# A change to a kernel

A Trainium2 kernel in raw Bass. Each change is traced through the code before it is run; then its result is given, and at the end why.

## The inputs

The reference program's inputs, by name, type and shape:

~~~text
L0_attn_x: float32 [8, 512, 128]
L0_attn_ln0_g: float32 [128]
L0_attn_ln0_b: float32 [128]
L0_attn_ln1_g: float32 [128]
L0_attn_ln1_b: float32 [128]
L0_attn_time_decay: float32 [128]
L0_attn_time_first: float32 [128]
L0_attn_tm_k: float32 [128]
L0_attn_tm_v: float32 [128]
L0_attn_tm_r: float32 [128]
L0_attn_Wk: float32 [128, 128]
L0_attn_Wv: float32 [128, 128]
L0_attn_Wr: float32 [128, 128]
L0_attn_Wo: float32 [128, 128]
L0_attn_cm_k: float32 [128]
L0_attn_cm_r: float32 [128]
L0_attn_Wck: float32 [128, 512]
L0_attn_Wcv: float32 [512, 128]
L0_attn_Wcr: float32 [128, 128]
L0_ffn_ln1_g: float32 [128]
L0_ffn_ln1_b: float32 [128]
L0_ffn_ln2_g: float32 [128]
L0_ffn_ln2_b: float32 [128]
L0_ffn_Wq: float32 [128, 128]
L0_ffn_Wk: float32 [128, 128]
L0_ffn_Wv: float32 [128, 128]
L0_ffn_Wo: float32 [128, 128]
L0_ffn_Wg: float32 [128, 8]
L0_ffn_W1: float32 [8, 128, 512]
L0_ffn_b1: float32 [8, 512]
L0_ffn_W2: float32 [8, 512, 128]
L0_ffn_b2: float32 [8, 128]
~~~

## The kernel

This version passes the check below. Parts that the changes do not touch are left out, as marked.

~~~python
from contextlib import ExitStack
import concourse.bass as bass
from concourse import mybir
F32 = mybir.dt.float32
F32R = mybir.dt.float32r
U32 = mybir.dt.uint32
ALU = mybir.AluOpType
ACT = mybir.ActivationFunctionType
AX_X = mybir.AxisListType.X
P = 128
EPS = 1e-5
VEC = ["L0_attn_ln0_g", "L0_attn_ln0_b", "L0_attn_ln1_g", "L0_attn_ln1_b", "L0_attn_time_decay",
       "L0_attn_time_first", "L0_attn_tm_k", "L0_attn_tm_v", "L0_attn_tm_r", "L0_attn_cm_k",
       "L0_attn_cm_r", "L0_ffn_ln1_g", "L0_ffn_ln1_b", "L0_ffn_ln2_g", "L0_ffn_ln2_b"]
SQUARE = ["L0_attn_Wk", "L0_attn_Wv", "L0_attn_Wr", "L0_attn_Wo", "L0_attn_Wcr",
# ... lines 16 to 18 left out
        self.sem, self.per, self.start = handle, per, start
    def at(self, b, k):
        return b * self.per + (k + self.start)
    def due(self, b, k):
        return not isinstance(b, int) or self.at(b, k) > self.start
class Chain:
    def __init__(self, engine, handle, per):
        self.engine, self.sem, self.per = engine, handle, per
    def begin(self, b, k=0):
        self.b, self.k = b, k
    def step(self, instruction):
        self.k += 1
        instruction.then_inc(self.sem, 1)
    def wait(self):
        self.engine.wait_ge(self.sem, self.b * self.per + self.k)
    def link(self, instruction):
        self.step(instruction)
        self.wait()
    def end(self):
        assert self.k == self.per, (self.sem, self.k, self.per)
def build(nc, t, out):
    x = t["L0_attn_x"]
    B, T, C = x.shape
    NT = T // P
    F = t["L0_attn_Wck"].shape[1]
    NF = F // P
    E = t["L0_ffn_Wg"].shape[1]
    H, DH = 16, C // 16
    G = 4
    NG = H // G
    HW = P // G
    RS = 3 * DH
    RM = RS + 2
# ... lines 52 to 54 left out
    with ExitStack() as ctx:
        def sb(name, shape, dt=F32):
            return ctx.enter_context(nc.sbuf_tensor(name, shape, dt))
        def bank(name, shape):
            return ctx.enter_context(nc.psum_tensor(name, shape, F32))
        def sig(name, per=1, start=0):
            return Signal(ctx.enter_context(nc.semaphore(name)), per, start)
        def sem(name):
            return ctx.enter_context(nc.semaphore(name))
        sq = {n: sb(n, [P, C]) for n in SQUARE}
        wck = sb("wck", [P, F])
        wcv = sb("wcv", [P, NF, C])
        wg = sb("wg", [P, E])
        b2 = sb("b2", [E, C])
        w1h = sb("w1h", [P, E, F], F32R)
        w1l = sb("w1l", [P, E, F], F32R)
        w2 = sb("w2", [P, E, NF, C])
        NV = len(VEC)
        rows = sb("rows", [NV + E * NF, P])
        cols = sb("cols", [P, NV + E * NF])
        ident = sb("ident", [P, P])
        half = sb("half", [P, NT])
# ... lines 77 to 83 stand in the diff
        col = {n: cols[:, i:i + 1] for i, n in enumerate(VEC)}
        X = sb("X", [P, NT, C])
        Z0 = sb("Z0", [P, NT, C])
        ZA = sb("ZA", [P, NT, C])
# ... lines 88 to 92 left out
        K = sb("K", [P, T])
        V = sb("V", [P, T])
        R = sb("R", [P, T])
# ... lines 96 to 106 left out
        KK = EE
# ... lines 108 to 110 left out
        HT = sb("HT", [P, T])
        QA = sb("QA", [P, NT, H, HW])
        KA = sb("KA", [P, NT, H, HW])
        VA = sb("VA", [P, NT, H, HW])
        KT = sb("KT", [P, NG, T], F32R)
        Q1 = sb("Q1", [P, NG, T], F32R)
# ... lines 117 to 122 left out
        NM = sb("NM", [P, NT, H])
        Q2 = sb("Q2", [P, 2, T], F32R)
        PT = sb("PT", [P, 2 * G, T])
        CT = sb("CT", [P, T])
        RD = sb("RD", [P, NT, G])
        CX = sb("CX", [P, NT, H, DH])
        Z1b = sb("Z1b", [P, NT, C])
        CXT = sb("CXT", [P, T])
        Y3 = sb("Y3", [P, NT, C])
        XZ = sb("XZ", [P, NT, C])
        RES = sb("RES", [P, NT, C])
        ZM = sb("ZM", [P, NT, C])
        MT = sb("MT", [P, T])
        MH = sb("MH", [P, T], F32R)
        ML = sb("ML", [P, T], F32R)
        H1 = sb("H1", [P, 2, NF, T])
# ... lines 139 to 142 left out
        EX = sb("EX", [P, NT, E])
        PR = sb("PR", [P, NT, E])
# ... lines 145 to 149 left out
        g1 = sb("g1", [P, NT])
        g2 = sb("g2", [P, NT])
        WT = sb("WT", [P, NT, E])
        WTT = CXT[0:E, :]
        psA = bank("psA", [P, T])
        psS = bank("psS", [P, 2, T])
        psT = bank("psT", [P, 2, T])
        psV = bank("psV", [P, T])
        psH = bank("psH", [P, T])
        psY = bank("psY", [P, T])
# ... lines 160 to 164 left out
        s_const = sem("s_const")
        s_colT = sem("s_colT")
        s_cols = sem("s_cols")
# ... lines 168 to 175 stand in the diff
                if isinstance(b, int) and b == 0:
                    return HEAD_USES.index(name)
                return b * len(USES) + (len(HEAD_USES) - len(USES) + USES.index(name))
            at = USES.index(name)
            if isinstance(b, int) and b == B - 1:
                at -= sum(u in HEAD_USES for u in USES[:at])
            return b * len(USES) + (len(HEAD_USES) + at)
        a_full = sem("a_full")
        a_taken = sem("a_taken")
# ... lines 185 to 203 left out
        hi_ready = sig("hi_ready", 2)
        hi_copied = sig("hi_copied", 2)
        NS, NX = NG * NT * G, NG * (NT * G + 1)
        s_full = sig("s_full", NS)
        s_taken = sig("s_taken", NS)
        t_full = sig("t_full", NX)
        t_taken = sig("t_taken", NX)
        m_ready = sig("m_ready", NG)
        v_full = sig("v_full", NG * NT)
        c_full = sig("c_full", NG)
# ... lines 214 to 227 stand in the diff
        ml_ready = sig("ml_ready")
        ex_ready = sig("ex_ready")
        wt_ready = sig("wt_ready")
        out_done = sig("out_done", 16, start=16)
        dve_h, dve_a, dve_c = sem("dve_h"), sem("dve_a"), sem("dve_c")
        dve_m, dve_x = sem("dve_m"), sem("dve_x")
        pool_h, pool_a, pool_c = sem("pool_h"), sem("pool_a"), sem("pool_c")
        def chunk(ap, c):
            return ap[:, c * P:(c + 1) * P]
        def heads(ap):
            return ap.rearrange("p (c h d) -> p c h d", h=H, d=DH)
        def tokens(ap):
            return ap.rearrange("p (c n) -> p c n", c=NT)
# ... lines 241 to 257 left out
        SLOTS, PER = 8 * NG, 8
        FIRST_HEAD = 20
        def extras(s, *parts):
            for b, table in parts:
                if b is not None:
                    for step in table.get(s, ()):
                        step(b)
        block = ctx.enter_context(nc.Block())
        @block.sync
        def _(sp):
            for i, n in enumerate(VEC):
                sp.dma_start(rows[i:i + 1, :], t[n].rearrange("(a n) -> a n", a=1)).then_inc(s_vec, 16)
            sp.dma_start(rows[NV:NV + E * NF, :],
                         t["L0_ffn_b1"].rearrange("e (c p) -> (e c) p", p=P)).then_inc(s_vec, 16)
            def load(b):
                if x_used.due(b, 0):
# ... lines 274 to 280 stand in the diff
            for n in SQUARE:
                sp.dma_start(sq[n][:, :], t[n]).then_inc(s_sq, 16)
            sp.dma_start(wck[:, :], t["L0_attn_Wck"]).then_inc(s_sq, 16)
            sp.dma_start(wcv[:, :, :], t["L0_attn_Wcv"].rearrange("(c p) n -> p c n", p=P)).then_inc(s_sq, 16)
            sp.dma_start(wg[:, :], t["L0_ffn_Wg"]).then_inc(s_sq, 16)
            sp.dma_start(b2[:, :], t["L0_ffn_b2"]).then_inc(s_sq, 16)
            sp.dma_start(w1, t["L0_ffn_W1"].rearrange("e p f -> p e f")).then_inc(s_w1, 16)
            sp.dma_start(w2[:, :, :, :], t["L0_ffn_W2"].rearrange("e (c p) n -> p e c n", p=P)).then_inc(s_w2, 16)
# ... lines 289 to 298 left out
        def _(pool):
# ... lines 300 to 343 left out
                shift(b, "ZA").then_inc(hd_ready.sem, 1)
# ... lines 345 to 348 left out
            def side(b):
                pool.wait_ge(exps_ready.sem, exps_ready.at(b, 1))
                pool.tensor_tensor(N2[:, :], EE[:, 3, :], V[:, :], ALU.mult).then_inc(n2_ready.sem, 1)
            def norm_1(b):
# ... lines 353 to 356 left out
            def tail_shift(b):
                shift(b, "xc").then_inc(d_ready.sem, 1)
            def square(b):
                for f in range(NF):
                    pool.wait_ge(a_taken, use(b, f"kk{f}") + 1)
                    pool.tensor_tensor(KK[:, f, :], KK[:, f, :], KK[:, f, :], ALU.mult).then_inc(kk_ready.sem, 1)
            def norm_2(b):
                pool.wait_ge(a_stats.sem, a_stats.at(b, 2))
# ... lines 365 to 381 stand in the diff
                own_c.begin(b)
                pool.wait_ge(c_stats.sem, c_stats.at(b, 1))
                apart(pool)
# ... lines 385 to 396 stand in the diff
            over(pool, turn)
        @block.scalar
        def _(act):
            act.wait_ge(s_colT, 1)
            act.activation(cols[:, :], psA[:, 0:NV + E * NF], ACT.Copy).then_inc(s_cols, 1)
# ... lines 402 to 408 stand in the diff
                act.wait_ge(a_full, use(b, "ZA") + 1)
                affine(XA[:, 1:T + 1], psA[:, :], "L0_attn_ln0_g", "L0_attn_ln0_b").then_inc(a_taken, 1)
            def head_kv(b):
                act.wait_ge(a_full, use(b, "K") + 1)
                act.activation(K[:, :], psA[:, :], ACT.Copy).then_inc(a_taken, 1)
                act.wait_ge(a_full, use(b, "V") + 1)
                act.activation(V[:, :], psA[:, :], ACT.Copy).then_inc(a_taken, 1)
                act.wait_ge(a_full, use(b, "R") + 1)
                act.activation(R[:, :], psA[:, :], ACT.Tanh, scale=0.5).then_inc(a_taken, 1)
# ... lines 418 to 423 left out
            def relu(f):
                def step(b):
                    act.wait_ge(a_full, use(b, f"kk{f}") + 1)
                    act.activation(KK[:, f, :], psA[:, :], ACT.Relu).then_inc(a_taken, 1)
                return step
            def receptance(b):
                act.wait_ge(a_full, use(b, "rr") + 1)
                act.activation(RT[:, :, :], tokens(psA[:, :]), ACT.Tanh, scale=0.5).then_inc(a_taken, 1)
            def rows_2(b):
                act.wait_ge(a_full, use(b, "zh") + 1)
                affine(HT[:, :], psA[:, :], "L0_ffn_ln1_g", "L0_ffn_ln1_b").then_inc(a_taken, 1)
            def take_kt(g):
                def step(b):
                    act.wait_ge(a_full, use(b, f"kt{g}") + 1)
                    act.activation(KT[:, g, :], psA[:, :], ACT.Copy).then_inc(a_taken, 1)
                return step
            def take_v(b):
                if v_full.due(b, 0):
                    act.wait_ge(v_full.sem, v_full.at(b, 0))
                act.wait_ge(a_full, use(b, "v") + 1)
                act.activation(VA[:, :, :, 0:DH], heads(psA[:, :]), ACT.Copy).then_inc(a_taken, 1)
            def q2(b, g):
                n = g * (NT * G + 1)
                act.wait_ge(t_full.sem, t_full.at(b, n + 1))
                act.activation(Q2[:, g % 2, :], psT[:, n % 2, :], ACT.Copy).then_inc(t_taken.sem, 1)
            def exps(b, g, c):
                for j in range(G):
                    n = g * (NT * G + 1) + 1 + c * G + j
                    if j == 0:
                        if v_full.due(b, g * NT + c - 1):
                            act.wait_ge(v_full.sem, v_full.at(b, g * NT + c - 1))
                    act.wait_ge(t_full.sem, t_full.at(b, n + 1))
# ... lines 456 to 497 stand in the diff
            pe.wait_ge(s_ident, 2)
            pe.wait_ge(s_vec, N_VEC)
            pe.transpose(psA[:, 0:NV + E * NF], rows[:, :], ident[0:NV + E * NF, 0:NV + E * NF]).then_inc(s_colT, 1)
# ... lines 501 to 503 left out
            def transposes(dst, src):
                for c in range(NT):
                    last = pe.transpose(chunk(dst, c), src[:, c, :], ident[:, :])
                return last
            def to_tokens(dst, src, w):
                for c in range(NT):
                    last = pe.matmul(chunk(dst, c), chunk(src, c), w, start=True, stop=True)
                return last
# ... lines 512 to 529 left out
            def channel_mix_in(f):
                def step(b):
                    if f == 0:
                        pe.wait_ge(mix_ready.sem, mix_ready.at(b, 1))
                    pe.wait_ge(a_taken, use(b, f"kk{f}"))
                    pe.matmul(psA[:, :], chunk(wck, f), MK[:, :], start=True, stop=True).then_inc(a_full, 1)
                return step
            def receptance(b):
                pe.wait_ge(mix_ready.sem, mix_ready.at(b, 2))
                pe.wait_ge(a_taken, use(b, "rr"))
                to_tokens(psA, MR, sq["L0_attn_Wcr"][:, :]).then_inc(a_full, 1)
            def channel_mix_out():
                for c in range(NT):
                    for f in range(NF):
                        last = pe.matmul(chunk(psA, c), chunk(KK[:, f, :], c), wcv[:, f, :],
                                         start=(f == 0), stop=(f == NF - 1))
                return last
            def channel_mix(b):
                pe.wait_ge(kk_ready.sem, kk_ready.at(b, NF))
                pe.wait_ge(a_taken, use(b, "kv"))
                channel_mix_out().then_inc(a_full, 1)
            def rows_2(b):
# ... lines 552 to 583 stand in the diff
                if t_taken.due(b, n - 1):
# ... lines 585 to 600 stand in the diff
                    if cx_ready.due(b, g):
                        pe.wait_ge(cx_ready.sem, cx_ready.at(b, g))
                for j in range(G):
                    r = slice(j * HW, (j + 1) * HW)
                    last = pe.matmul(psV[r, :], VA[:, c, g * G + j, :], PT[:, (c % 2) * G + j, :],
                                     start=(c == 0), stop=(c == NT - 1))
                last.then_inc(v_full.sem, 1)
            def context(b, g):
                pe.wait_ge(ct_ready.sem, ct_ready.at(b, g + 1))
                for c in range(NT):
                    last = pe.transpose(chunk(psV, c), chunk(CT, c), ident[:, :])
# ... lines 612 to 634 stand in the diff
                for c in range(NT):
# ... lines 636 to 697 stand in the diff
            own_h = Chain(dve, dve_h, 3)
# ... lines 699 to 705 stand in the diff
            dve.wait_ge(s_wrow, 2)
            dve.tensor_scalar(wrow[:, :], wrow[:, :], wdec[:, 0:1], None, ALU.add).then_inc(s_wrow, 1)
            dve.wait_ge(s_wrow, 3)
            dve.wait_ge(s_const, N_CONST)
            dve.tensor_copy(idle_dve[:, :], half[:, 0:1]).then_inc(y_taken.sem, 1)
            def split_w1():
                dve.wait_ge(s_w1, 16)
                dve.tensor_copy(w1h[:, :, :], w1).then_inc(s_wrow, 1)
                dve.wait_ge(s_wrow, 4)
                dve.tensor_tensor(w1l[:, :, :], w1, w1h[:, :, :].bitcast(F32), ALU.subtract).then_inc(s_w1s, 1)
            def stats(own, src, st, mv):
                for c in range(NT):
                    last = dve.bn_stats(st[:, c, :], src[:, c, :])
# ... lines 719 to 721 left out
                for c in range(NT):
                    last = dve.bn_aggr(mv[:, c, :], st[:, c, :])
                return last
            def normed(dst, src, mv, rs):
                for c in range(NT):
                    last = dve.tensor_scalar(dst[:, c, :], src[:, c, :], mv[:, c, 0:1], rs[:, c:c + 1],
# ... lines 728 to 772 left out
            def stats_1(b):
# ... lines 774 to 777 left out
            def norm_1(b):
                dve.wait_ge(a_rstd.sem, a_rstd.at(b, 1))
                normed(ZA, Y1, mvA, rsA[:, 0, :]).then_inc(za_ready.sem, 1)
            def mixes(b):
# ... lines 782 to 784 left out
            def stats_2(b):
                dve.wait_ge(a_taken, use(b, "rr") + 1)
                own_a.link(dve.tensor_scalar(RT[:, :, :], RT[:, :, :], 0.5, 0.5, ALU.mult, ALU.add))
                dve.wait_ge(a_full, use(b, "kv") + 1)
                dve.tensor_tensor(RT[:, :, :], tokens(psA[:, :]), RT[:, :, :], ALU.mult).then_inc(a_taken, 1)
                own_a.link(dve.tensor_tensor(Y1[:, :, :], Y1[:, :, :], X[:, :, :], ALU.add))
                dve.wait_ge(a_taken, use(b, "kv") + 1)
                if kept.due(b, 0):
                    dve.wait_ge(kept.sem, kept.at(b, 0))
                dve.tensor_tensor(X1[:, :, :], RT[:, :, :], Y1[:, :, :], ALU.add).then_inc(x_used.sem, 1)
                dve.wait_ge(x_used.sem, x_used.at(b, 1))
                stats(own_a, X1, stA, mvA).then_inc(a_stats.sem, 1)
                own_a.end()
            def norm_2(b):
# ... lines 799 to 831 stand in the diff
            def context(b, g):
# ... lines 833 to 840 stand in the diff
                                  RD[:, :, :].unsqueeze(3).to_broadcast([P, NT, G, DH]), ALU.mult).then_inc(cx_ready.sem, 1)
                if g == NG - 1:
                    own_x.end()
# ... lines 844 to 854 stand in the diff
                normed(ZM, Y3, mvC, rsC[:, 0, :]).then_inc(zm_ready.sem, 1)
# ... lines 856 to 865 stand in the diff
                own_c.link(dve.reciprocal(g2[:, :], g1[:, :]))
                own_c.step(dve.tensor_tensor(PR[:, :, :], EX[:, :, :], bc(g2[:, :]), ALU.mult))
                own_c.wait()
                apart(dve)
                for c in range(NT):
                    last = dve.max(M8[:, c, :], PR[:, c, :])
                own_c.step(last)
                own_c.wait()
                apart(dve)
                for c in range(NT):
                    last = dve.max_index(I8[:, c, :], M8[:, c, :], PR[:, c, :])
                own_c.link(last)
                own_c.link(dve.tensor_copy(IF[:, :, :], I8[:, :, 0:2]))
                experts = iota[:, :].unsqueeze(1).to_broadcast([P, NT, E])
                dve.tensor_tensor(K0[:, :, :], experts, bc(IF[:, :, 0]), ALU.is_equal)
                own_c.link(dve.tensor_tensor(K1[:, :, :], experts, bc(IF[:, :, 1]), ALU.is_equal))
                own_c.link(dve.tensor_tensor(K0[:, :, :], K0[:, :, :], K1[:, :, :], ALU.add))
                own_c.link(dve.tensor_tensor(K1[:, :, :], PR[:, :, :], K0[:, :, :], ALU.mult))
                own_c.link(dve.tensor_reduce(g1[:, :], K1[:, :, :], AX_X, ALU.add))
# ... lines 885 to 898 stand in the diff
                last.then_inc(y_taken.sem, 1)
# ... lines 900 to 927 stand in the diff
_INS = VEC + SQUARE + ["L0_attn_x", "L0_attn_Wck", "L0_attn_Wcv", "L0_ffn_Wg", "L0_ffn_W1", "L0_ffn_b1",
                       "L0_ffn_W2", "L0_ffn_b2"]
# ... lines 930 to 945 left out
~~~

## The check

Each version is built for the chip and then run in the instruction-level simulator with its race detector on. The run must end, and the outputs must be finite and agree with the reference within bounds. A version can fail by a data race, a semaphore race, a deadlock, NaN or inf, wrong values, a read of memory that it has not written, or a refusal by the build. The simulator fills memory that was never written with NaN and refuses most reads of bytes that still belong to an earlier tile. The race detector takes semaphore waits and drains, with what follows from them, as order. Queue order serves between TensorE's matmuls and transposes, except in the row-tile case below; on another engine it does not order a compute instruction's write after an earlier compute instruction's read, whatever the distance. It also counts as data races, when nothing orders them, two engines on one PSUM bank and 32-partition quadrant, reads included; two matmuls from different row tiles of one tiling mode into one bank and quadrant; and two Pool instructions in which different Q7 cores both read or both write the same 16 partitions, the cores being counted from each operand's start partition. A wait on an engine's compute instruction covers its earlier compute instructions. Most reads of SBUF or PSUM bytes last written under another tensor's name are refused, padding included.

## Change 1, to the kernel above

~~~diff
--- before.py
+++ after.py
@@ -77,7 +77,6 @@
         iota = sb("iota", [P, E])
         idle = sb("idle", [P, 2, 16])
         idle_turn = [0, 0]
-        idle_act = sb("idle_act", [P, 1])
         idle_dve = sb("idle_dve", [P, 1])
         wdec = sb("wdec", [P, 1])
         wrow = sb("wrow", [P, T])
@@ -168,8 +167,8 @@
         s_dec = sem("s_dec")
         s_wrow = sem("s_wrow")
         s_w1s = sem("s_w1s")
-        USES = ["wo", "xc"] + [f"kk{f}" for f in range(NF)] + ["rr", "kv", "zh", "q", "k", "ZA", "kt0", "qt0",
-                "kt1", "qt1", "K", "V", "R", "kt2", "qt2", "kt3", "qt3", "v"]
+        USES = ["wo", "xc"] + [f"kk{f}" for f in range(NF)] + ["rr", "kv", "zh", "k", "kt0", "q", "ZA", "qt0",
+                "K", "V", "R", "kt1", "qt1", "v", "kt2", "qt2", "kt3", "qt3"]
         HEAD_USES = [u for u in USES if u.isupper()]
         def use(b, name):
             if name in HEAD_USES:
@@ -214,14 +213,23 @@
         ct_ready = sig("ct_ready", NG)
         cx_ready = sig("cx_ready", NG)
         kept = sig("kept")
-        NH, NY = 3 + E * NF, 3 + E
-        H_GATE = 2 + 2 * NF
+        NH = 6 + E * NF
+        H_CTX, H_OUT, H_ROWS, H_LOGITS, H_GATE, H_BIAS = 0, 1, 2, 3, 4 + 2 * NF, 5 + 2 * NF
         h_full = sig("h_full", NH)
-        h_taken = sig("h_taken", NH, start=1)
-        y_full = sig("y_full", NY)
-        y_taken = sig("y_taken", NY, start=1)
+        h_taken = sig("h_taken", NH)
+        y_full = sig("y_full", E)
+        y_taken = sig("y_taken", E, start=1)
         def h_use(e, f):
-            return 2 + e * NF + f + (e >= 2)
+            return 4 + e * NF + f + 2 * (e >= 2)
+        SCORES = (2, 3, 4, 4, 3, 0, 0, 0)
+        def score_tiles(k):
+            return range(sum(SCORES[:k]), sum(SCORES[:k + 1]))
+        def expert_chunks(s):
+            if s < 6:
+                return []
+            if s < 30:
+                return [divmod(s - 6, NT)]
+            return [(6, 2 * (s - 30)), (6, 2 * (s - 30) + 1)]
         c_stats = sig("c_stats")
         c_rstd = sig("c_rstd")
         zm_ready = sig("zm_ready")
@@ -274,7 +282,7 @@
                     sp.wait_ge(x_used.sem, x_used.at(b, 0))
                 sp.dma_start(X[:, :, :], x[b].rearrange("(c p) n -> p c n", p=P)).then_inc(x_in.sem, 16)
             def store(b):
-                sp.wait_ge(y_taken.sem, y_taken.at(b, NY))
+                sp.wait_ge(y_taken.sem, y_taken.at(b, E))
                 sp.dma_start(out[b].rearrange("(c p) n -> p c n", p=P), RES[:, :, :]).then_inc(out_done.sem, 16)
             sp.sem_inc(out_done.sem, 16)
             load(0)
@@ -365,17 +373,18 @@
                 apart(pool)
                 rstd(own_a, mvA, rsA, True).then_inc(a_rstd.sem, 1)
                 own_a.end()
-            def copy_hi(b):
+            def copy_k(b):
                 pool.wait_ge(hi_ready.sem, hi_ready.at(b, 1))
                 apart(pool)
-                pool.tensor_copy(QA[:, :, :, DH:2 * DH], QA[:, :, :, 0:DH]).then_inc(hi_copied.sem, 1)
+                pool.tensor_copy(KA[:, :, :, 2 * DH:RS], KA[:, :, :, 0:DH]).then_inc(hi_copied.sem, 1)
+            def copy_q(b):
                 pool.wait_ge(hi_ready.sem, hi_ready.at(b, 2))
                 apart(pool)
-                pool.tensor_copy(KA[:, :, :, 2 * DH:RS], KA[:, :, :, 0:DH]).then_inc(hi_copied.sem, 1)
+                pool.tensor_copy(QA[:, :, :, DH:2 * DH], QA[:, :, :, 0:DH]).then_inc(hi_copied.sem, 1)
             def keep(b):
                 pool.wait_ge(z1_ready.sem, z1_ready.at(b, 1))
-                if y_taken.due(b - 1, 1):
-                    pool.wait_ge(y_taken.sem, y_taken.at(b - 1, 1))
+                if h_taken.due(b - 1, H_BIAS + 1):
+                    pool.wait_ge(h_taken.sem, h_taken.at(b - 1, H_BIAS + 1))
                 pool.tensor_tensor(XZ[:, :, :], X1[:, :, :], Z1[:, :, :], ALU.add)
                 pool.tensor_scalar(Z1b[:, :, :], Z1[:, :, :], 1.0, None, ALU.mult).then_inc(kept.sem, 1)
             def c_norm(b):
@@ -385,12 +394,12 @@
                 rstd(own_c, mvC, rsC, False).then_inc(c_rstd.sem, 1)
                 own_c.end()
             def c_split(b):
-                pool.wait_ge(h_taken.sem, h_taken.at(b, 2))
+                pool.wait_ge(h_taken.sem, h_taken.at(b, H_ROWS + 1))
                 pool.tensor_tensor(ML[:, :], MT[:, :], MH[:, :].bitcast(F32), ALU.subtract).then_inc(ml_ready.sem, 1)
             HEAD = {20: (head_norm,), 24: (head_shift,), 27: (head_sigmoid,)}
-            TAIL = {4: (side,), 8: (norm_1,), 10: (tail_shift,), 13: (square,), 17: (norm_2,), 22: (copy_hi,)}
-            CORE = {6: (keep,)}
-            POST = {2: (c_norm,), 4: (c_split,)}
+            TAIL = {4: (side,), 8: (norm_1,), 10: (tail_shift,), 13: (square,), 17: (norm_2,), 20: (copy_k,), 22: (copy_q,)}
+            CORE = {12: (keep,)}
+            POST = {0: (c_norm,), 3: (c_split,)}
             def turn(tail, head, core, post, slots=range(SLOTS)):
                 for s in slots:
                     extras(s, (post, POST), (core, CORE), (tail, TAIL), (head, HEAD))
@@ -402,7 +411,6 @@
             act.wait_ge(s_cols, 1)
             act.activation(wdec[:, :], col["L0_attn_time_decay"], ACT.Exp).then_inc(s_dec, 1)
             act.wait_ge(s_const, N_CONST)
-            act.activation(idle_act[:, :], half[:, 0:1], ACT.Copy).then_inc(h_taken.sem, 1)
             def affine(dst, src, g, c):
                 return act.activation(dst, src, ACT.Identity, bias=col[c], scale=col[g])
             def head_rows(b):
@@ -456,42 +464,47 @@
                     act.activation(PT[:, (c % 2) * G + j, :], psT[:, n % 2, :], ACT.Exp,
                                    scale=SCALE).then_inc(t_taken.sem, 1)
             def c_ctx(b):
-                act.wait_ge(h_full.sem, h_full.at(b, 1))
+                act.wait_ge(h_full.sem, h_full.at(b, H_CTX + 1))
                 act.activation(CXT[:, :], psH[:, :], ACT.Copy).then_inc(h_taken.sem, 1)
             def c_norm(b):
-                act.wait_ge(h_full.sem, h_full.at(b, 2))
+                act.wait_ge(h_full.sem, h_full.at(b, H_ROWS + 1))
                 affine(MH[:, :], psH[:, :], "L0_ffn_ln2_g", "L0_ffn_ln2_b")
                 affine(MT[:, :], psH[:, :], "L0_ffn_ln2_g", "L0_ffn_ln2_b").then_inc(h_taken.sem, 1)
             def c_gate(b):
-                act.wait_ge(y_taken.sem, y_taken.at(b, 2))
+                act.wait_ge(h_taken.sem, h_taken.at(b, H_LOGITS + 1))
                 act.activation(EX[:, :, :], EX[:, :, :], ACT.Exp).then_inc(ex_ready.sem, 1)
             def c_gate_t(b):
                 act.wait_ge(h_full.sem, h_full.at(b, H_GATE + 1))
                 act.activation(WTT, psH[0:E, :], ACT.Copy).then_inc(h_taken.sem, 1)
             def gelu(b, e, f):
                 if e >= 2 and f == 0:
-                    act.wait_ge(y_full.sem, y_full.at(b, 2 + e - 1))
+                    act.wait_ge(y_full.sem, y_full.at(b, e - 1))
                 act.wait_ge(h_full.sem, h_full.at(b, h_use(e, f) + 1))
                 act.activation(H1[:, e % 2, f, :], psH[:, :], ACT.Gelu_apprx_tanh,
                                bias=cols[:, NV + e * NF + f:NV + e * NF + f + 1]).then_inc(h_taken.sem, 1)
             HEAD = {23: (head_rows,), 26: (head_kv,)}
             TAIL = {0: (wkv_exps,), 10: (rows_1,), 13: (relu(0), relu(1)), 14: (relu(2), relu(3)), 15: (receptance,),
-                    20: (rows_2,), 23: (take_kt(0),), 25: (take_kt(1),), 27: (take_kt(2),), 28: (take_kt(3), take_v)}
-            POST = {0: (c_ctx,), 3: (c_norm,), 8: (c_gate,), 12: (c_gate_t,)}
+                    19: (rows_2,), 21: (take_kt(0),), 28: (take_kt(1),), 29: (take_v,), 30: (take_kt(2),), 31: (take_kt(3),)}
+            POST = {2: (c_norm,), 8: (c_gate_t,)}
             def turn(tail, head, core, post, slots=range(SLOTS)):
                 for s in slots:
                     g, k = divmod(s, PER)
+                    chunks = (k - NT) % 2 * 2, (k - NT) % 2 * 2 + 1
+                    if post is not None and s in (4,):
+                        c_gate(post)
+                    if k >= NT and post is not None:
+                        gelu(post, 2 * g + (k - NT) // 2, chunks[0])
                     extras(s, (post, POST), (head, HEAD), (tail, TAIL))
                     if k < NT and core is not None:
                         exps(core, g, k)
-                    if k == 6:
+                    if k == 5:
                         nxt = core if g + 1 < NG else tail
                         if nxt is not None:
                             q2(nxt, (g + 1) % NG)
                     if k >= NT and post is not None:
-                        e, f = 2 * g + (k - NT) // 2, (k - NT) % 2 * 2
-                        gelu(post, e, f)
-                        gelu(post, e, f + 1)
+                        gelu(post, 2 * g + (k - NT) // 2, chunks[1])
+                if core is not None:
+                    c_ctx(core)
             over(act, turn)
         @block.tensor
         def _(pe):
@@ -552,32 +565,38 @@
                 pe.wait_ge(za_ready.sem, za_ready.at(b, 2))
                 pe.wait_ge(a_taken, use(b, "zh"))
                 transposes(psA, ZA).then_inc(a_full, 1)
-            def project_qk(b):
+            def project_k(b):
                 pe.wait_ge(a_taken, use(b, "zh") + 1)
-                for u, n in (("q", "L0_ffn_Wq"), ("k", "L0_ffn_Wk")):
-                    pe.wait_ge(a_taken, use(b, u))
-                    to_tokens(psA, HT, sq[n][:, :]).then_inc(a_full, 1)
+                pe.wait_ge(a_taken, use(b, "k"))
+                to_tokens(psA, HT, sq["L0_ffn_Wk"][:, :]).then_inc(a_full, 1)
+            def project_q(b):
+                pe.wait_ge(a_taken, use(b, "q"))
+                to_tokens(psA, HT, sq["L0_ffn_Wq"][:, :]).then_inc(a_full, 1)
             def project_v(b):
                 pe.wait_ge(a_taken, use(b, "v"))
                 to_tokens(psA, HT, sq["L0_ffn_Wv"][:, :]).then_inc(a_full, 1)
-            def turn_qk(g):
+            def turn_k(g):
                 def step(b):
-                    if g == 0:
-                        pe.wait_ge(hi_copied.sem, hi_copied.at(b, 2))
-                    for u, parts in ((f"kt{g}", KA), (f"qt{g}", QA)):
-                        pe.wait_ge(a_taken, use(b, u))
-                        transposes(psA, parts[:, :, g * G:(g + 1) * G, :].rearrange("p c h w -> p c (h w)")).then_inc(a_full, 1)
+                    pe.wait_ge(hi_copied.sem, hi_copied.at(b, 1))
+                    pe.wait_ge(a_taken, use(b, f"kt{g}"))
+                    transposes(psA, KA[:, :, g * G:(g + 1) * G, :].rearrange("p c h w -> p c (h w)")).then_inc(a_full, 1)
                 return step
-            def scores(b, g, c):
-                if c == 0:
+            def turn_q(g):
+                def step(b):
+                    pe.wait_ge(hi_copied.sem, hi_copied.at(b, 2))
+                    pe.wait_ge(a_taken, use(b, f"qt{g}"))
+                    transposes(psA, QA[:, :, g * G:(g + 1) * G, :].rearrange("p c h w -> p c (h w)")).then_inc(a_full, 1)
+                return step
+            def score(b, g, u):
+                c, j = divmod(u, G)
+                n = g * NT * G + u
+                if u == 0:
                     pe.wait_ge(a_taken, use(b, f"qt{g}") + 1)
-                for j in range(G):
-                    n = (g * NT + c) * G + j
-                    if s_taken.due(b, n - 1):
-                        pe.wait_ge(s_taken.sem, s_taken.at(b, n - 1))
-                    r = slice(j * HW, j * HW + RS)
-                    pe.matmul(psS[:, n % 2, :], chunk(Q1[r, g, :], c), KT[r, g, :],
-                              start=True, stop=True).then_inc(s_full.sem, 1)
+                if s_taken.due(b, n - 1):
+                    pe.wait_ge(s_taken.sem, s_taken.at(b, n - 1))
+                r = slice(j * HW, j * HW + RS)
+                pe.matmul(psS[:, n % 2, :], chunk(Q1[r, g, :], c), KT[r, g, :],
+                          start=True, stop=True).then_inc(s_full.sem, 1)
             def q2(b, g):
                 n = g * (NT * G + 1)
                 pe.wait_ge(m_ready.sem, m_ready.at(b, g + 1))
@@ -585,16 +604,15 @@
                     pe.wait_ge(t_taken.sem, t_taken.at(b, n - 1))
                 transposes(psT[:, n % 2, :], QA[:, :, g * G:(g + 1) * G, :].rearrange(
                     "p c h w -> p c (h w)")).then_inc(t_full.sem, 1)
-            def scores_t(b, g, c):
-                if c == 0:
-                    pe.wait_ge(t_taken.sem, t_taken.at(b, g * (NT * G + 1) + 1))
-                for j in range(G):
-                    n = g * (NT * G + 1) + 1 + c * G + j
-                    if t_taken.due(b, n - 1):
-                        pe.wait_ge(t_taken.sem, t_taken.at(b, n - 1))
-                    r = slice(j * HW, j * HW + RM)
-                    pe.matmul(psT[:, n % 2, :], chunk(KT[r, g, :], c), Q2[r, g % 2, :],
-                              start=True, stop=True).then_inc(t_full.sem, 1)
+            def score_t(b, g, c, j):
+                n = g * (NT * G + 1) + 1 + c * G + j
+                if c == 0 and j == 0:
+                    pe.wait_ge(t_taken.sem, t_taken.at(b, n))
+                if t_taken.due(b, n - 1):
+                    pe.wait_ge(t_taken.sem, t_taken.at(b, n - 1))
+                r = slice(j * HW, j * HW + RM)
+                pe.matmul(psT[:, n % 2, :], chunk(KT[r, g, :], c), Q2[r, g % 2, :],
+                          start=True, stop=True).then_inc(t_full.sem, 1)
             def times_v(b, g, c):
                 pe.wait_ge(t_taken.sem, t_taken.at(b, g * (NT * G + 1) + 1 + (c + 1) * G))
                 if c == 0:
@@ -612,23 +630,21 @@
                 last.then_inc(c_full.sem, 1)
             def c_ctx(b):
                 pe.wait_ge(cx_ready.sem, cx_ready.at(b, NG))
-                if h_taken.due(b, 0):
-                    pe.wait_ge(h_taken.sem, h_taken.at(b, 0))
+                if h_taken.due(b, H_CTX):
+                    pe.wait_ge(h_taken.sem, h_taken.at(b, H_CTX))
                 transposes(psH, CX[:, :, :, :].rearrange("p c h d -> p c (h d)")).then_inc(h_full.sem, 1)
             def c_out(b):
-                pe.wait_ge(h_taken.sem, h_taken.at(b, 1))
-                if y_taken.due(b, 0):
-                    pe.wait_ge(y_taken.sem, y_taken.at(b, 0))
-                to_tokens(psY, CXT, sq["L0_ffn_Wo"][:, :]).then_inc(y_full.sem, 1)
+                pe.wait_ge(h_taken.sem, h_taken.at(b, H_OUT))
+                to_tokens(psH, CXT, sq["L0_ffn_Wo"][:, :]).then_inc(h_full.sem, 1)
             def c_norm(b):
+                pe.wait_ge(h_taken.sem, h_taken.at(b, H_ROWS))
                 pe.wait_ge(zm_ready.sem, zm_ready.at(b, 1))
                 transposes(psH, ZM).then_inc(h_full.sem, 1)
             def c_logits(b):
-                pe.wait_ge(h_taken.sem, h_taken.at(b, 2))
-                pe.wait_ge(y_taken.sem, y_taken.at(b, 1))
-                for c in range(NT):
-                    last = pe.matmul(psY[:, c * E:(c + 1) * E], chunk(MT, c), wg[:, :], start=True, stop=True)
-                last.then_inc(y_full.sem, 1)
+                pe.wait_ge(h_taken.sem, h_taken.at(b, H_LOGITS))
+                for c in range(NT):
+                    last = pe.matmul(psH[:, c * E:(c + 1) * E], chunk(MT, c), wg[:, :], start=True, stop=True)
+                last.then_inc(h_full.sem, 1)
             def c_gate(b):
                 pe.wait_ge(wt_ready.sem, wt_ready.at(b, 1))
                 pe.wait_ge(h_taken.sem, h_taken.at(b, H_GATE))
@@ -636,62 +652,83 @@
                     last = pe.transpose(chunk(psH[0:E, :], c), WT[:, c, :], ident[:, :])
                 last.then_inc(h_full.sem, 1)
             def c_bias(b):
-                pe.wait_ge(h_taken.sem, h_taken.at(b, H_GATE + 1))
-                pe.wait_ge(y_taken.sem, y_taken.at(b, 2 + E))
-                to_tokens(psY, WTT, b2[:, :]).then_inc(y_full.sem, 1)
+                pe.wait_ge(h_taken.sem, h_taken.at(b, H_BIAS))
+                to_tokens(psH, WTT, b2[:, :]).then_inc(h_full.sem, 1)
             def hidden(b, e, f):
                 if e == 0 and f == 0:
-                    pe.wait_ge(ml_ready.sem, ml_ready.at(b, 1))
                     pe.wait_ge(s_w1s, 1)
                 pe.wait_ge(h_taken.sem, h_taken.at(b, h_use(e, f)))
                 w = slice(f * P, (f + 1) * P)
                 pe.matmul(psH[:, :], w1h[:, e, w], MH[:, :], start=True, stop=False)
-                pe.matmul(psH[:, :], w1h[:, e, w], ML[:, :], start=False, stop=False)
-                pe.matmul(psH[:, :], w1l[:, e, w], MH[:, :], start=False, stop=True).then_inc(h_full.sem, 1)
-            def expert(b, e, c):
-                if c == 0:
+                pe.matmul(psH[:, :], w1l[:, e, w], MH[:, :], start=False, stop=False)
+                if e == 0 and f == 0:
+                    pe.wait_ge(ml_ready.sem, ml_ready.at(b, 1))
+                pe.matmul(psH[:, :], w1h[:, e, w], ML[:, :], start=False, stop=True).then_inc(h_full.sem, 1)
+            def expert(b, e, c, f):
+                if c == 0 and f == 0:
                     pe.wait_ge(s_w2, 16)
                     pe.wait_ge(h_taken.sem, h_taken.at(b, h_use(e, NF - 1) + 1))
-                    pe.wait_ge(y_taken.sem, y_taken.at(b, 2 + e))
-                for f in range(NF):
-                    last = pe.matmul(chunk(psY, c), chunk(H1[:, e % 2, f, :], c), w2[:, e, f, :],
-                                     start=(f == 0), stop=(f == NF - 1))
-                if c == NT - 1:
+                    pe.wait_ge(y_taken.sem, y_taken.at(b, e))
+                last = pe.matmul(chunk(psY, c), chunk(H1[:, e % 2, f, :], c), w2[:, e, f, :],
+                                 start=(f == 0), stop=(f == NF - 1))
+                if c == NT - 1 and f == NF - 1:
                     last.then_inc(y_full.sem, 1)
             HEAD = {23: (head_rows,), 26: (head_kv,)}
             TAIL = {7: (time_mix_out,), 10: (rows_1,), 13: (channel_mix_in(0), channel_mix_in(1)),
-                    14: (channel_mix_in(2), channel_mix_in(3)), 15: (receptance,), 16: (channel_mix,), 20: (rows_2,),
-                    22: (project_qk,), 23: (turn_qk(0),), 25: (turn_qk(1),), 27: (turn_qk(2),),
-                    28: (turn_qk(3), project_v)}
-            POST = {0: (c_ctx,), 1: (c_out,), 3: (c_norm,), 4: (c_logits,), 11: (c_gate,)}
+                    14: (channel_mix_in(2), channel_mix_in(3)), 15: (receptance,), 16: (channel_mix,), 19: (rows_2,),
+                    20: (project_k,), 21: (turn_k(0),), 22: (project_q,), 24: (turn_q(0),), 28: (turn_k(1), turn_q(1)),
+                    29: (project_v,), 30: (turn_k(2), turn_q(2)), 31: (turn_k(3), turn_q(3))}
+            POST = {0: (c_out,), 2: (c_norm,), 3: (c_logits,), 8: (c_gate,), 9: (c_bias,)}
             def turn(tail, head, core, post, slots=range(SLOTS)):
                 for s in slots:
                     g, k = divmod(s, PER)
                     nxt = core if g + 1 < NG else tail
-                    extras(s, (post, POST), (head, HEAD), (tail, TAIL))
-                    if k < NT:
-                        if nxt is not None:
-                            scores(nxt, (g + 1) % NG, k)
-                        if core is not None:
-                            scores_t(core, g, k)
-                            if k:
-                                times_v(core, g, k - 1)
+                    tiles = score_tiles(k) if nxt is not None else ()
+                    chunks = expert_chunks(s) if post is not None else ()
+                    early = [(e, c) for e, c in chunks if c == NT - 1 or s == SLOTS - 1]
+                    late = [(e, c) for e, c in chunks if c == 0 or s == SLOTS - 2]
+                    mid = [(e, c) for e, c in chunks if (e, c) not in early + late]
+                    if k < NT or post is None:
+                        extras(s, (post, POST), (head, HEAD), (tail, TAIL))
+                    for e, c in early:
+                        for f in range(NF):
+                            expert(post, e, c, f)
                     if k == NT and core is not None:
                         times_v(core, g, NT - 1)
                     if k == 5 and nxt is not None:
                         q2(nxt, (g + 1) % NG)
+                    if k < NT:
+                        for j in range(G):
+                            if core is not None:
+                                score_t(core, g, k, j)
+                            if j >= G - len(tiles):
+                                score(nxt, (g + 1) % NG, tiles[j - G + len(tiles)])
+                            for e, c in mid:
+                                expert(post, e, c, j)
+                            if k and j == 1 and core is not None:
+                                times_v(core, g, k - 1)
+                    elif post is not None:
+                        hidden(post, 2 * g + (k - NT) // 2, (k - NT) % 2 * 2)
+                    if k >= NT:
+                        for u in tiles:
+                            score(nxt, (g + 1) % NG, u)
+                        for e, c in mid:
+                            for f in range(NF):
+                                expert(post, e, c, f)
                     if k == 5 and core is not None:
                         context(core, g)
                     if k >= NT and post is not None:
-                        for i in range(2):
-                            e, f = 2 * g + (k - NT) // 2, (k - NT) % 2 * 2 + i
-                            hidden(post, e, f)
-                            if e:
-                                expert(post, e - 1, f)
+                        extras(s, (post, POST), (head, HEAD), (tail, TAIL))
+                        hidden(post, 2 * g + (k - NT) // 2, (k - NT) % 2 * 2 + 1)
+                    for e, c in late:
+                        for f in range(NF):
+                            expert(post, e, c, f)
+                if core is not None:
+                    c_ctx(core)
                 if post is not None:
                     for c in range(NT):
-                        expert(post, E - 1, c)
-                    c_bias(post)
+                        for f in range(NF):
+                            expert(post, E - 1, c, f)
             over(pe, turn)
         @block.vector
         def _(dve):
@@ -699,7 +736,7 @@
             own_a = Chain(dve, dve_a, 11)
             own_m = Chain(dve, dve_m, NG)
             own_x = Chain(dve, dve_x, NG)
-            own_c = Chain(dve, dve_c, 14)
+            own_c = Chain(dve, dve_c, 13)
             dve.wait_ge(s_dec, 1)
             dve.tensor_scalar(wdec[:, :], wdec[:, :], -1.0, None, ALU.mult).then_inc(s_wrow, 1)
             dve.memset(wrow[:, :], 0.0).then_inc(s_wrow, 1)
@@ -799,33 +836,38 @@
                 dve.wait_ge(a_rstd.sem, a_rstd.at(b, 2))
                 normed(ZA, X1, mvA, rsA[:, 3, :]).then_inc(za_ready.sem, 1)
                 normed(Z1, X1, mvA, rsA[:, 0, :]).then_inc(z1_ready.sem, 1)
-            def split_qk(b):
+            def split_k(b):
+                dve.wait_ge(a_full, use(b, "k") + 1)
+                dve.tensor_copy(KA[:, :, :, 0:DH].bitcast(F32R), heads(psA[:, :])).then_inc(hi_ready.sem, 1)
+                dve.wait_ge(hi_ready.sem, hi_ready.at(b, 1))
+                dve.tensor_tensor(KA[:, :, :, DH:2 * DH], heads(psA[:, :]), KA[:, :, :, 0:DH],
+                                  ALU.subtract).then_inc(a_taken, 1)
+            def split_q(b):
                 if t_full.due(b - 1, (NG - 1) * (NT * G + 1) + 1):
                     dve.wait_ge(t_full.sem, t_full.at(b - 1, (NG - 1) * (NT * G + 1) + 1))
-                for i, (u, parts, lo) in enumerate((("q", QA, 2 * DH), ("k", KA, DH))):
-                    dve.wait_ge(a_full, use(b, u) + 1)
-                    dve.tensor_copy(parts[:, :, :, 0:DH].bitcast(F32R), heads(psA[:, :])).then_inc(hi_ready.sem, 1)
-                    dve.wait_ge(hi_ready.sem, hi_ready.at(b, i + 1))
-                    dve.tensor_tensor(parts[:, :, :, lo:lo + DH], heads(psA[:, :]), parts[:, :, :, 0:DH],
-                                      ALU.subtract).then_inc(a_taken, 1)
+                dve.wait_ge(a_full, use(b, "q") + 1)
+                dve.tensor_copy(QA[:, :, :, 0:DH].bitcast(F32R), heads(psA[:, :])).then_inc(hi_ready.sem, 1)
+                dve.wait_ge(hi_ready.sem, hi_ready.at(b, 2))
+                dve.tensor_tensor(QA[:, :, :, 2 * DH:RS], heads(psA[:, :]), QA[:, :, :, 0:DH],
+                                  ALU.subtract).then_inc(a_taken, 1)
             def take_qt(g):
                 def step(b):
                     dve.wait_ge(a_full, use(b, f"qt{g}") + 1)
                     dve.tensor_copy(Q1[:, g, :], psA[:, :]).then_inc(a_taken, 1)
                 return step
-            def maxima(b, g, c):
-                for j in range(G):
-                    n = (g * NT + c) * G + j
-                    dve.wait_ge(s_full.sem, s_full.at(b, n + 1))
-                    dve.tensor_reduce(NM[:, c, g * G + j:g * G + j + 1], psS[:, n % 2, :], AX_X, ALU.max,
-                                      negate=True).then_inc(s_taken.sem, 1)
-                if c == NT - 1:
-                    own_m.begin(b, g)
-                    dve.wait_ge(s_taken.sem, s_taken.at(b, (g + 1) * NT * G))
-                    hs = slice(g * G, (g + 1) * G)
-                    own_m.link(dve.tensor_copy(QA[:, :, hs, RS].bitcast(F32R), NM[:, :, hs]))
-                    dve.tensor_tensor(QA[:, :, hs, RS + 1], NM[:, :, hs], QA[:, :, hs, RS],
-                                      ALU.subtract).then_inc(m_ready.sem, 1)
+            def maximum(b, g, u):
+                c, j = divmod(u, G)
+                n = g * NT * G + u
+                dve.wait_ge(s_full.sem, s_full.at(b, n + 1))
+                dve.tensor_reduce(NM[:, c, g * G + j:g * G + j + 1], psS[:, n % 2, :], AX_X, ALU.max,
+                                  negate=True).then_inc(s_taken.sem, 1)
+            def maxima_beside_q(b, g):
+                own_m.begin(b, g)
+                dve.wait_ge(s_taken.sem, s_taken.at(b, (g + 1) * NT * G))
+                hs = slice(g * G, (g + 1) * G)
+                own_m.link(dve.tensor_copy(QA[:, :, hs, RS].bitcast(F32R), NM[:, :, hs]))
+                dve.tensor_tensor(QA[:, :, hs, RS + 1], NM[:, :, hs], QA[:, :, hs, RS],
+                                  ALU.subtract).then_inc(m_ready.sem, 1)
             def context_t(b, g):
                 dve.wait_ge(v_full.sem, v_full.at(b, (g + 1) * NT))
                 dve.tensor_copy(CT[:, :], psV[:, :]).then_inc(ct_ready.sem, 1)
@@ -833,8 +875,8 @@
                 dve.wait_ge(c_full.sem, c_full.at(b, g + 1))
                 if g == 0:
                     own_x.begin(b)
-                    if h_full.due(b - 1, 1):
-                        dve.wait_ge(h_full.sem, h_full.at(b - 1, 1))
+                    if h_full.due(b - 1, H_CTX + 1):
+                        dve.wait_ge(h_full.sem, h_full.at(b - 1, H_CTX + 1))
                 ctx4 = psV[:, :].rearrange("p (c j w) -> p c j w", c=NT, w=HW)
                 own_x.link(dve.reciprocal(RD[:, :, :], ctx4[:, :, :, DH]))
                 dve.tensor_tensor(CX[:, :, g * G:(g + 1) * G, :], ctx4[:, :, :, 0:DH],
@@ -844,11 +886,10 @@
             def c_ctx(b):
                 own_c.begin(b)
                 dve.wait_ge(kept.sem, kept.at(b, 1))
-                if out_done.due(b, 0):
-                    dve.wait_ge(out_done.sem, out_done.at(b, 0))
-                dve.wait_ge(y_full.sem, y_full.at(b, 1))
-                own_c.link(dve.tensor_tensor(Y3[:, :, :], tokens(psY[:, :]), Z1b[:, :, :], ALU.add))
-                dve.tensor_tensor(RES[:, :, :], tokens(psY[:, :]), XZ[:, :, :], ALU.add).then_inc(y_taken.sem, 1)
+                dve.wait_ge(h_full.sem, h_full.at(b, H_OUT + 1))
+                dve.tensor_tensor(XZ[:, :, :], tokens(psH[:, :]), XZ[:, :, :], ALU.add)
+                dve.tensor_tensor(Y3[:, :, :], tokens(psH[:, :]), Z1b[:, :, :], ALU.add).then_inc(h_taken.sem, 1)
+                dve.wait_ge(h_taken.sem, h_taken.at(b, H_OUT + 1))
                 stats(own_c, Y3, stC, mvC).then_inc(c_stats.sem, 1)
             def c_norm(b):
                 dve.wait_ge(c_rstd.sem, c_rstd.at(b, 1))
@@ -856,10 +897,10 @@
             def bc(v):
                 return v.unsqueeze(2).to_broadcast([P, NT, E])
             def c_gate(b):
-                dve.wait_ge(y_full.sem, y_full.at(b, 2))
-                logits = psY[:, 0:NT * E].rearrange("p (c e) -> p c e", e=E)
+                dve.wait_ge(h_full.sem, h_full.at(b, H_LOGITS + 1))
+                logits = psH[:, 0:NT * E].rearrange("p (c e) -> p c e", e=E)
                 own_c.link(dve.tensor_reduce(g1[:, :], logits, AX_X, ALU.max))
-                dve.tensor_tensor(EX[:, :, :], logits, bc(g1[:, :]), ALU.subtract).then_inc(y_taken.sem, 1)
+                dve.tensor_tensor(EX[:, :, :], logits, bc(g1[:, :]), ALU.subtract).then_inc(h_taken.sem, 1)
             def c_top(b):
                 dve.wait_ge(ex_ready.sem, ex_ready.at(b, 1))
                 own_c.link(dve.tensor_reduce(g1[:, :], EX[:, :, :], AX_X, ALU.add))
@@ -885,14 +926,15 @@
                 own_c.link(dve.reciprocal(g2[:, :], g1[:, :]))
                 dve.tensor_tensor(WT[:, :, :], K1[:, :, :], bc(g2[:, :]), ALU.mult).then_inc(wt_ready.sem, 1)
             def c_bias(b):
-                dve.wait_ge(y_full.sem, y_full.at(b, NY))
-                dve.wait_ge(y_taken.sem, y_taken.at(b, NY - 1))
-                dve.tensor_tensor(RES[:, :, :], tokens(psY[:, :]), RES[:, :, :], ALU.add).then_inc(y_taken.sem, 1)
+                dve.wait_ge(h_full.sem, h_full.at(b, H_BIAS + 1))
+                dve.wait_ge(out_done.sem, out_done.at(b, 0))
+                dve.tensor_tensor(RES[:, :, :], tokens(psH[:, :]), XZ[:, :, :], ALU.add).then_inc(h_taken.sem, 1)
             def add_expert(b, e):
-                dve.wait_ge(y_full.sem, y_full.at(b, 3 + e))
-                dve.wait_ge(y_taken.sem, y_taken.at(b, 2 + e))
+                dve.wait_ge(y_full.sem, y_full.at(b, e + 1))
                 if e == 0:
-                    dve.wait_ge(wt_ready.sem, wt_ready.at(b, 1))
+                    dve.wait_ge(h_taken.sem, h_taken.at(b, H_BIAS + 1))
+                else:
+                    dve.wait_ge(y_taken.sem, y_taken.at(b, e))
                 for c in range(NT):
                     last = dve.scalar_tensor_tensor(out=RES[:, c, :], in0=chunk(psY, c), scalar=WT[:, c, e:e + 1],
                                                     in1=RES[:, c, :], op0=ALU.mult, op1=ALU.add)
@@ -900,28 +942,32 @@
                 if e == E - 1:
                     own_c.end()
             HEAD = {20: (head_stats,), 22: (head_norm,), 25: (head_mixes,), 28: (wkv_args,)}
-            TAIL = {4: (wkv_scans,), 5: (wkv_out,), 8: (stats_1,), 9: (norm_1,), 12: (mixes,), 17: (stats_2,), 19: (norm_2,),
-                    22: (split_qk,), 23: (take_qt(0),), 25: (take_qt(1),), 27: (take_qt(2),), 28: (take_qt(3),)}
-            POST = {2: (c_ctx,), 3: (c_norm,), 5: (c_gate,), 9: (c_top,)}
+            TAIL = {4: (wkv_scans,), 5: (wkv_out,), 8: (stats_1,), 9: (norm_1,), 12: (mixes,), 17: (stats_2,), 18: (norm_2,),
+                    20: (split_k,), 22: (split_q,), 24: (take_qt(0),), 28: (take_qt(1),), 30: (take_qt(2),), 31: (take_qt(3),)}
+            POST = {0: (c_ctx,), 1: (c_norm,), 3: (c_gate,), 4: (c_top,), 9: (c_bias,)}
             def turn(tail, head, core, post, slots=range(SLOTS)):
                 for s in slots:
                     g, k = divmod(s, PER)
                     nxt = core if g + 1 < NG else tail
-                    extras(s, (post, POST), (tail, TAIL), (head, HEAD))
-                    if k < NT and nxt is not None:
-                        maxima(nxt, (g + 1) % NG, k)
-                    if k == 4 and core is not None:
+                    if k != NT:
+                        extras(s, (post, POST), (tail, TAIL), (head, HEAD))
+                    if k == 5 and core is not None:
                         context_t(core, g)
+                    if nxt is not None:
+                        for u in score_tiles(k):
+                            maximum(nxt, (g + 1) % NG, u)
+                        if k == 4:
+                            maxima_beside_q(nxt, (g + 1) % NG)
+                    if k == NT:
+                        extras(s, (post, POST), (tail, TAIL), (head, HEAD))
                     if k == 6 and core is not None:
                         context(core, g)
-                    if post is not None and k in (3, 6):
-                        e = 2 * g - (1 if k == 6 else 2)
-                        if e >= 0:
-                            add_expert(post, e)
+                    if post is not None:
+                        for e, c in expert_chunks(s):
+                            if c == NT - 1:
+                                add_expert(post, e)
                 if post is not None:
-                    add_expert(post, E - 2)
                     add_expert(post, E - 1)
-                    c_bias(post)
                 if isinstance(tail, int) and tail == 0:
                     split_w1()
             over(dve, turn)
~~~

### Trace

1. Hunks in order.
- `idle_act` goes away.
- `USES` is reordered; it numbers `a_full`/`a_taken`.
- `NH` becomes 6+E*NF and `h_taken` starts at 0. The y signals shrink to E. `SCORES`, `score_tiles` and `expert_chunks` are new.
- `store` waits for `y_taken` at E.
- Pool: `copy_k`/`copy_q` are split; `keep` moves to slot 12 and waits on `h_taken`; `c_norm` and `c_split` move.
- Act: the idle increment goes; `c_ctx` runs at the turn's end; the gate and take slots move, and the first gelu of a slot now comes before the extras.
- PE: q and k projections and turns are split; scores are interleaved with expert chunks; out, logits and bias move from psY to psH.
- DVE: the `own_c` count is 13; maxima are per tile; XZ takes the out projection in place; `c_bias` moves to slot 9.

2. Sizes. The code's forms fit NT=4, NF=4, E=8, NG=4, 32 slots. `SCORES` sums 2+3+4+4+3=16=NT*G. Tiles are 0-1, 2-4, 5-8, 9-12, 13-15. With two tiles, j=2,3 give `tiles[0]`, `tiles[1]`; an empty tuple gives none. Every score is issued once and in order, and DVE takes the same ranges.

3. Does PE issue psA uses in `USES` order? Slots: wo 7, xc 10, kk 13/14, rr 15, kv 16, zh 19, k 20, kt0 21, q 22, ZA 23, qt0 24, K V R 26, kt1 qt1 28, v 29, kt2 qt2 30, kt3 qt3 31. This is the new list exactly. The takers sit at DVE 20, Act 21, DVE 22, Act 23, DVE 24, Act 26, Act 28, DVE 28, Act 29, then 30 and 31. Each PE use waits for the previous take, so mixed engines on `a_taken` stay in one order. `HEAD_USES` stays ZA, K, V, R.

4. psH numbering: ctx 0, out 1, rows 2, logits 3, e=0 at 4-7, e=1 at 8-11, gate 12, bias 13, e=2 from 14. The last is `4 + 31 + 2` = 37, and NH=38. Batch 0's `c_ctx` waits for nothing on `h_taken`, and with start 0 that is right: nobody used psH before. Batch 1 waits for 38, the last gelu of batch 0. DVE adds 2, 4 and 14; Act adds the rest. Each PE write waits for the full earlier count, so no two engines meet in the bank.

5. Is the end-of-turn `c_ctx(core)` a cycle? PE waits `cx_ready` at NG, given by DVE `context` in slot 30, fed by PE's slot 29. PE also waits for gelu(7,3), whose `hidden` it issued in slot 31. Act's `c_ctx` follows that gelu. DVE's `add_expert(E - 1)` needs PE experts issued after `c_ctx`, but slot 30 comes earlier in DVE's queue. No cycle.

6. CXT also holds WTT. Act rewrites CXT after `h_full` of the next ctx, past PE's `c_bias` of slot 9. The gate write follows PE's `c_out`. The view name is unchanged.

7. Post slots. Slot 0: PE `c_out` waits for 1, DVE adds, Pool `c_norm` follows `c_stats`. Slot 1: DVE ZM. Slot 2: transposes, Act MH/MT. Slot 3: logits, DVE gate, Pool ML. Slot 4: Act's `c_gate` before gelu waits for 4, already given by DVE. DVE's `c_top` comes after its maxima; PE's slot-4 scores need only those maxima. Slot 8: gate, after `wt_ready` and 12 takes. Slot 9: bias waits for 13. All advance.

8. XZ. Pool writes XZ before the Z1b instruction that signals `kept`; DVE waits for it. The in-place XZ add carries no increment, but the later Y3 add does, and `dve.wait_ge(h_taken.sem, h_taken.at(b, H_OUT + 1))` covers both before stats and `c_bias`. Pool's next `keep` waits for `h_taken.at(b - 1, 14)`, DVE's read of XZ. For b=0 that is -24, not due. `keep` in slot 12 precedes `stats_2` in 17, which waits for `kept` before overwriting X1; Z1 follows in 18.

9. RES and WT. `c_bias` waits `out_done` at 16b+16; b=0 is met by `sp.sem_inc(out_done.sem, 16)`, and store(0) cannot be issued before DVE passes. Expert 0 waits for 14 takes, which is the RES write; expert e waits for e earlier adds. WT reaches DVE through PE's `wt_ready` wait, gate, bias, `h_full`. Could the next batch's WT write pass expert 7's read? DVE first waits on its own later Y3 increment, which covers that read.

10. Expert chunks. s=6 gives (0,0), s=9 (0,3), s=29 (5,3), s=30 (6,0),(6,1), s=31 (6,2),(6,3). The early/mid/late split puts each chunk in exactly one list. Expert 0 starts late in slot 6, after hidden slots 4-5. `y_full` rises at c=3,f=3 only. Gelu(2,0) in slot 12 needs expert 0, done in 9; gelu(7,0) in 30 needs six experts, done early in 29. PE waits `y_taken.at(b, e)`; DVE adds 5 in slot 29 and 6 in slot 31. Interleaved matmuls go to psT, psS and psV, so no second accumulation group opens in psY.

11. QA/KA. `split_k` signals hi 1 and `split_q` hi 2, as Pool's copies expect. `turn_k(0)` waits for copy 1 and for k's take, which is the low half; `turn_q(0)` waits for copy 2. QA's reuse waits for the previous batch's group-3 q2 in slot 21. KA's reuse follows `a_full` for k, past its last transposes. KT[3] is rewritten in 31, after score_t reads in 24-27. VA is rewritten after all 16 `v_full` and after `project_v`.

12. With post None, PE runs extras before slot 28's scores while DVE takes maxima first. Is that a lock? `turn_k(1)` waits for R (Act), `turn_q(1)` for kt1 (Act, slot 28). Neither needs DVE's slot-28 work; scores follow, then DVE takes qt1 before slot 29's v. In slot 20 `project_k` needs only Act's zh. It closes.

13. `times_v` after j=1 waits for the previous chunk's exps. Act's exps of chunk c wait for `v_full` through c-2, issued a slot earlier. `q2` in k=5 follows `maxima_beside_q` in k=4 on DVE. `context_t` in k=5 follows `times_v` in k=4, and PE reaches `context` after q2 and one hidden. Row-tiled scores reuse a bank only after its take, which meets the Trainium skill's PSUM page: different row tiles must not write one bank together.

14. `own_c`: stats link 1 (left out; the old total 14 fits it), gate 1, top 11, giving 13 once the Y3 link is gone. `hidden` moves the ML product last under its wait, with start on the first product and stop on the last. Space shrinks. Pool gets no PSUM operand.

15. Aliases of X1 and Z1 and the `over` schedule are left out; nothing printed contradicts them. The riskiest new access is the in-place XZ add with no increment, closed by the `H_OUT + 1` wait; next is `c_ctx(core)` at the turn's end, closed by the 38-count. The forecast is a pass.

Verdict before the run: it passes the check (chance of passing: 83 in 100).

### Result

The version passed the check.

## Why change 1 passed

A near version failed with a data race:

~~~text
PsumBankConflict: PSUM bank conflict (core 0): PE WRITE(psY) and the earlier DVE READ(psY) both use PSUM bank 7, partitions 0-31, and nothing orders them: the earlier instruction is DVE instruction #520 and engine PE is only synchronized with DVE instructions through #516.
[cut]
~~~

From that version to this one:

~~~diff
--- before.py
+++ after.py
@@ -687,5 +687,5 @@
                     chunks = expert_chunks(s) if post is not None else ()
                     early = [(e, c) for e, c in chunks if c == NT - 1 or s == SLOTS - 1]
-                    late = [(e, c) for e, c in chunks if c == 0]
+                    late = [(e, c) for e, c in chunks if c == 0 or s == SLOTS - 2]
                     mid = [(e, c) for e, c in chunks if (e, c) not in early + late]
                     if k < NT or post is None:
~~~

In slot 30 `expert_chunks` returns (6,0) and (6,1). Only `expert` with `c == 0 and f == 0` issues `pe.wait_ge(y_taken.sem, y_taken.at(b, e))`, so chunk (6,0) must be queued before any other chunk of expert 6. The line `late = [(e, c) for e, c in chunks if c == 0 or s == SLOTS - 2]` puts both chunks in `late`, in order. PE therefore waits for the take of expert 5 before either chunk writes psY.

In the near version `c == 0` alone left (6,1) in `mid`, and `mid` is issued before `late`. Its matmuls reached psY with no wait for DVE's `add_expert(post, 5)`, issued in slot 29. The message reports such a pair: a PE write to psY in bank 7, an earlier DVE read #520, and PE synchronized only through #516. The pair is likely (6,1) against expert 5's reads; the message names neither.

The rule, from the check and the PSUM page, is that two engines on one bank and quadrant must be ordered. For experts 0 to 5 chunk 0 comes at least a slot before chunks 1 to 3, slot 31's chunks follow slot 30's wait, and expert 7's chunks are issued in order after the slots.

On a chip. No chip run of this version is shown, and a pass in the simulator leaves that open.

The trace in hindsight. The forecast was right. Step 10 decided it, but only in part: it showed each chunk in exactly one list and that PE waits `y_taken.at(b, e)`. It did not say that this wait sits only in chunk 0, nor that `mid` runs before `late`, so the one place where order could break, slot 30, was not closed. Step 15 named XZ and `c_ctx(core)` as the riskiest instead. Step 14's stats link and step 15's aliases and `over` schedule rested on left-out lines; the pass settles those doubts for the simulator only.

To carry over. When chunks of one accumulation are spread over several issue lists and only the first chunk carries the wait for the PSUM bank, list the issue order in every slot, especially slots that hold two chunks, and check that the waiting chunk comes first.
